# Residual stages of attention, convolution and feed-forward layers over 2048 tokens

A Trainium2 kernel in raw Bass, and a series of changes to it. Each change is traced through the code, then its result is given.

The kernel keeps 2048 tokens of width 128 in `X` and runs a list of stages that update it, with `XN`, `XNT`, `CTX` and one shared `arena` as working buffers. Each engine has a `Lane`, which records its steps and gives each counted step a number on that engine's semaphore; a later step names such tokens to wait for them, and a DMA adds 16 to the semaphore of its channel. Queries and keys are split into three bf16 parts by `split_turn`, and `heads_attention` gathers them from DRAM into two `QP`/`KP` slots, one group of four heads per slot. For each of 16 units the PE and VectorE find row maxima, which return through `m_dram` as three extra rows of `QP`; the scores then go to ScalarE for the exponential and back to the PE in `values`. The maxima of the next unit wait in `pending` and are issued between the scores of the current one, while `settle()` makes every lane wait for the last counted step of all lanes.

## The inputs

The reference program's inputs, by name, type and shape:

~~~text
L0_attn_input_data: float32 [1, 2048, 128]
L0_attn_qk: float32 [128, 128]
L0_attn_ov: float32 [128, 128]
L0_ffn_W: float32 [128, 128]
L0_ffn_b: float32 [128]
L0_ffn_V_r: float32 [128, 32]
L0_ffn_C: float32 [128, 32]
L1_attn_a: float32 [32, 64]
L1_attn_b: float32 [32, 64]
L1_attn_c: float32 [32, 64]
L1_ffn_w12: float32 [8, 512, 128]
L1_ffn_w3: float32 [8, 128, 256]
L1_ffn_gate_w: float32 [8, 128]
L2_attn_Wq: float32 [128, 128]
L2_attn_bq: float32 [128]
L2_attn_Wk: float32 [128, 128]
L2_attn_bk: float32 [128]
L2_attn_Wv: float32 [128, 128]
L2_attn_bv: float32 [128]
L2_attn_Wo: float32 [128, 128]
L2_attn_bo: float32 [128]
L2_ffn_w_gate: int32 [384, 128]
L2_ffn_w_up: int32 [384, 128]
L2_ffn_w_down: int32 [128, 384]
L3_attn_Wq: float32 [128, 128]
L3_attn_bq: float32 [128]
L3_attn_Wk: float32 [128, 128]
L3_attn_bk: float32 [128]
L3_attn_Wv: float32 [128, 128]
L3_attn_bv: float32 [128]
L3_attn_Wo: float32 [128, 128]
L3_attn_bo: float32 [128]
L3_ffn_q_w: float32 [128, 128]
L3_ffn_k_w: float32 [128, 128]
L3_ffn_v_w: float32 [128, 128]
L3_ffn_out_w: float32 [128, 128]
L3_ffn_gate_w: float32 [128, 128]
L3_ffn_gate_b: float32 [128]
L3_ffn_scale_w: float32 [16, 8]
L3_ffn_n1_g: float32 [128]
L3_ffn_n1_b: float32 [128]
L3_ffn_n2_g: float32 [128]
L3_ffn_n2_b: float32 [128]
L3_ffn_moe_gate_w: float32 [128, 8]
L3_ffn_moe_gate_b: float32 [8]
L3_ffn_w1: float32 [8, 128, 256]
L3_ffn_b1: float32 [8, 256]
L3_ffn_ln_g: float32 [8, 256]
L3_ffn_ln_b: float32 [8, 256]
L3_ffn_w2: float32 [8, 256, 128]
L3_ffn_b2: float32 [8, 128]
L3_ffn_res_scale: float32 [8]
~~~

## The kernel

This version passes the check below. Parts that the changes do not touch are left out, as marked.

~~~python
from contextlib import ExitStack
import numpy as np
import concourse.bass as bass
from concourse import mybir
F32 = mybir.dt.float32
BF16 = mybir.dt.bfloat16
I32 = mybir.dt.int32
U32 = mybir.dt.uint32
ALU = mybir.AluOpType
ACT = mybir.ActivationFunctionType
AX = mybir.AxisListType.X
P = 128
T = 2048
NT = T // P
CH = 512
NC = T // CH
TPC = CH // P
HEADS = 16
HD = P // HEADS
GH = 4
NG = HEADS // GH
SPLIT = 3
TERMS = SPLIT * SPLIT
KR = TERMS * HD
KM = KR + SPLIT
VW = 2 * HD
E = 8
H1 = 256
H2 = 384
NK = 32
KD = 64
CPK = P // NK
NEG = -1.0e30
EPS = 1e-5
EARLY = dict(ident=P, flip=P, mask_q=P, mask_k=P, qk=P, ov=P, w0T=P, b0=P, vrT=P, cT=P, gate1=E,
             wqkv2=3 * P, bqkv2=3 * P, wo2=P, bo2=P, cos2=NT * 16, sin2=NT * 16, iota=E,
             ka=KD, kab=KD, kc=NK)
LATE = dict(wqkv3=3 * P, bqkv3=3 * P, wo3=P, bo3=P, cos3=NT * 16, sin3=NT * 16,
            mqkv=3 * P, mout=P, mgate=P, mgateb=P, mscale=P, n1g=P, n1b=P, n2g=P, n2b=P,
            moeg=E, moeb=E, table=3 * H1 + P + 1)
def columns(names):
    at, out = 0, {}
    for name, n in names.items():
        out[name] = (at, at + n)
        at += n
    return out, at
EARLY_AT, EARLY_N = columns(EARLY)
LATE_AT, LATE_N = columns(LATE)
class Lane:
    def __init__(self, sem):
        self.sem, self.count, self.steps, self.waited = sem, 0, [], {}
    def wait(self, *tokens):
        for token in tokens:
            if token is None:
                continue
            sem, count = token
            if count > self.waited.get(id(sem), 0):
                self.waited[id(sem)] = count
                self.steps.append(lambda eng, s=sem, c=count: eng.wait_ge(s, c))
    def do(self, make, *after, mark=True):
        self.wait(*after)
        if not mark:
            self.steps.append(make)
            return None
        self.count += 1
        self.steps.append(lambda eng, m=make, s=self.sem: m(eng).then_inc(s, 1))
        return (self.sem, self.count)
    def last(self):
        return (self.sem, self.count) if self.count else None
    def dma(self, channel, out, in_, *after):
        self.wait(*after)
        channel[1] += 16
        self.steps.append(lambda eng, o=out, i=in_, s=channel[0]: eng.dma_start(o, i).then_inc(s, 16))
        return (channel[0], channel[1])
def build(nc, d, out, stages=range(12)):
    with ExitStack() as ctx:
        def sb(name, shape, dt=F32):
            return ctx.enter_context(nc.sbuf_tensor(name, shape, dt))
        def sem(name):
            return ctx.enter_context(nc.semaphore(name))
        X = sb("X", [P, NT, P])
        XN = sb("XN", [P, NT, P])
        XNT = sb("XNT", [P, T])
        CTX = sb("CTX", [P, NT, P])
        VA = sb("VA", [P, NT, HEADS, VW])
        ARENA = 24576
# ... lines 87 to 89 left out
        IDB = sb("IDB", [P, P], BF16)
        MQB = sb("MQB", [P, P], BF16)
        MKB = sb("MKB", [P, P], BF16)
        WEFF = sb("WEFF", [P, P])
# ... lines 94 to 110 left out
        ps = ctx.enter_context(nc.psum_tensor("ps", [P, 8 * CH], F32))
        k_dram = nc.dram_tensor("k_dram", (NK, P + T), F32, kind="Internal").ap()
        parts_dram = nc.dram_tensor("parts_dram", (2, SPLIT, NG, HD, GH * T), BF16, kind="Internal").ap()
        m_dram = nc.dram_tensor("m_dram", (2, 48, P), BF16, kind="Internal").ap()
        def bank(b, n=1):
            return ps[:, b * CH:(b + n) * CH]
        V, S, M, G, Y = (Lane(sem(n)) for n in ("vector_done", "scalar_done", "tensor_done", "gpsimd_done", "sync_done"))
        lanes = (V, S, M, G, Y)
        def channel(name):
            return [sem(name), 0]
# ... lines 121 to 128 left out
        def settle(*more):
            tokens = [lane.last() for lane in lanes]
            for lane in lanes:
                lane.wait(*tokens, *more)
        class Arena:
            def __init__(self, at=0):
                self.at = at
            def take(self, *shape):
                n = int(np.prod(shape))
                ap = arena[:, self.at:self.at + n]
                self.at += n
                assert self.at <= ARENA
                if len(shape) == 2:
                    ap = ap.rearrange("p (a b) -> p a b", a=shape[0])
                elif len(shape) == 3:
                    ap = ap.rearrange("p (a b c) -> p a b c", a=shape[0], b=shape[1])
                return ap
        def ep(name, rows=P):
            a, b = EARLY_AT[name]
            return early[0:rows, a:b]
        def lp(name, rows=P):
            a, b = LATE_AT[name]
            return early[0:rows, a:b]
        def bc(ap, n):
            return ap.unsqueeze(1).broadcast_to((ap.shape[0], n, ap.shape[1]))
        def bcl(ap, n):
            return ap.unsqueeze(len(ap.shape)).broadcast_to(tuple(ap.shape) + (n,))
        def tiles(ap, n=TPC):
            return ap.rearrange("p (a b) -> p a b", a=n)
        x_in = Y.dma(ch_x, X[:, :, :], d["x"].rearrange("(i p) d -> p i d", p=P))
# ... lines 159 to 163 left out
        IDF = sb("IDF", [P, P])
# ... lines 165 to 167 left out
        for lane in (V, S, M, G):
            lane.wait(x_in, early_in)
        def stats(src, width=P):
            seen = [V.do(lambda e, i=i: e.bn_stats(stat[:, i, :], src[:, i, :])) for i in range(NT)]
            for i in range(NT):
                done = V.do(lambda e, i=i: e.bn_aggr(mv[:, i, :], stat[:, i, :]), seen[i])
            root = S.do(lambda e: e.activation(sd[:, :], mv[:, :, 1], ACT.Sqrt, bias=eps[:, 0:1]), done, eps_set)
            return V.do(lambda e: e.reciprocal(rs[:, :], sd[:, :]), root)
        def normal(dst, src, ready):
            return [V.do(lambda e, i=i: e.tensor_scalar(dst[:, i, :], src[:, i, :], mv[:, i, 0:1], rs[:, i:i + 1],
                                                        ALU.subtract, ALU.mult), ready) for i in range(NT)]
        def turn(dst, src, made, banks=(0, 1)):
            out, free = [], [None, None]
            for c in range(NC):
                b = banks[c % 2]
                for i in range(TPC * c, TPC * c + TPC):
                    t = M.do(lambda e, i=i, b=b: e.transpose(bank(b)[:, (i % TPC) * P:(i % TPC + 1) * P],
                                                             src[:, i, :], IDF[:, :]), made[i], free[c % 2])
                lane = (S, V)[c % 2]
                if lane is S:
                    t = S.do(lambda e, b=b, c=c: e.activation(dst[:, c * CH:(c + 1) * CH], bank(b), ACT.Copy), t)
                else:
                    t = V.do(lambda e, b=b, c=c: e.tensor_copy(dst[:, c * CH:(c + 1) * CH], bank(b)), t)
                free[c % 2] = t
                out.append(t)
            return out
        def norm_turn():
            made = normal(XN, X, stats(X))
            return turn(XNT, XN, made)
        def token_product(weights, cols, ready, use, banks=(2, 3), lhs=XNT):
            n = CH // cols if cols <= P else 1
            free = [None, None]
            for k, i0 in enumerate(range(0, NT, n)):
                b = banks[k % 2]
                for i in range(i0, i0 + n):
                    t = M.do(lambda e, i=i, b=b, i0=i0: e.matmul(
                        bank(b)[:, (i - i0) * cols:(i - i0 + 1) * cols], lhs[:, i * P:(i + 1) * P], weights,
                        start=True, stop=True), ready[i // TPC], free[k % 2])
                free[k % 2] = use(i0, n, bank(b)[:, 0:n * cols], t)
            return free
        def lowrank_weight():
            t = M.do(lambda e: e.matmul(bank(0)[:, 0:P], ep("vrT", 32), ep("cT", 32), start=True, stop=True))
            return V.do(lambda e: e.tensor_tensor(WEFF[:, :], bank(0)[:, 0:P], ep("w0T"), ALU.add), t)
        def lowrank_ffn():
            turned = norm_turn()
            def add(i0, n, acc, t):
                xs = X[:, i0:i0 + n, :]
                t = V.do(lambda e: e.scalar_tensor_tensor(xs, tiles(acc, n), 0.5, xs, ALU.mult, ALU.add), t)
                V.do(lambda e: e.scalar_tensor_tensor(xs, bc(ep("b0"), n), 0.5, xs, ALU.mult, ALU.add), t)
                return t
            token_product(WEFF[:, :], P, turned, add)
            settle()
        def wide_attention():
            a = Arena()
            QT = a.take(T)
            prow = [a.take(T) for _ in range(2)]
            pT = [a.take(T) for _ in range(2)]
            AT = a.take(T)
# ... lines 226 to 291 left out
            turned = turn(AT, CTX, made)
            def add(i0, n, acc, t):
                xs = X[:, i0:i0 + n, :]
                return V.do(lambda e: e.tensor_tensor(xs, tiles(acc, n), xs, ALU.add), t)
            token_product(ep("ov"), P, turned, add, lhs=AT)
            settle()
        def conv_kernels():
            a = Arena()
            R = 2 * NK
            chain = a.take(KD, KD + 1)
            K = a.take(KD, R)
            KT = a.take(NK, KD)
            G2 = [a.take(NK, KD) for _ in range(2)]
            T2 = [a.take(NK, KD) for _ in range(2)]
            SQ = a.take(NK, NK)
# ... lines 307 to 350 left out
                    def power(h):
                        return K[0:KD, :, h]
                    def power_t(h):
                        return KT[0:KD, h, :]
                else:
                    g, gt = G2[n.bit_length() % 2], T2[n.bit_length() % 2]
                    def power(h, g=g):
                        return g[0:KD, h, :]
                    def power_t(h, gt=gt):
                        return gt[0:KD, h, :]
# ... lines 361 to 396 left out
        def convolution():
            a = Arena()
            U = a.take(NK, 2 * NT * CPK)
# ... lines 400 to 402 left out
            def load(h):
                src = bass.AP(tensor=k_dram.tensor, offset=h * (P + T) + 1, ap=[[1, P], [1, T]])
                loaded[h] = Y.dma(ch_toep[h % 4], toep[h % 4], src, read[h - 4] if h >= 4 else None)
# ... lines 406 to 439 left out
        def route(logits_made):
            best = [V.do(lambda e, i=i: e.max(top[:, i, :], lg[:, i, :]), *logits_made) for i in range(NT)]
            found = [V.do(lambda e, i=i: e.max_index(topi[:, i, :], top[:, i, :], lg[:, i, :]), best[i]) for i in range(NT)]
            idx = V.do(lambda e: e.tensor_copy(topf[:, :, :], topi[:, :, :]), *found)
            df, ex, den, p0, p1 = (small[:, 3 + k, :] for k in range(5))
            t = V.do(lambda e: e.tensor_tensor(df, top[:, :, 1], top[:, :, 0], ALU.subtract))
            t = S.do(lambda e: e.activation(ex, df, ACT.Exp), t)
            t = V.do(lambda e: e.tensor_scalar(den, ex, 1.0, None, ALU.add), t)
            t = V.do(lambda e: e.reciprocal(p0, den), t)
            return V.do(lambda e: e.tensor_tensor(p1, p0, ex, ALU.mult), t), idx, p0, p1
        def hidden(W1, W2col, ready, chunk, dst, freed, si, tilesn):
            done = []
            for k in range(tilesn):
# ... lines 453 to 465 left out
        def expert_ffn():
# ... lines 467 to 469 left out
            HT = [a.take(2 * E, CH) for _ in range(2)]
# ... lines 471 to 474 left out
            logits = []
            def keep(i0, n, acc, t):
                t = V.do(lambda e: e.tensor_copy(lg[:, i0:i0 + n, :], tiles(acc, n)), t)
                logits.append(t)
                return t
# ... lines 480 to 491 left out
            weights = V.do(lambda e: e.tensor_scalar(prob[:, :, :], prob[:, :, :], 0.5, None, ALU.mult), t)
            M.wait(w_in, logits[0])
            freed = {"h1": [None] * 2, "h2": [logits[0]] * 2, "dst": [None] * 2}
            ofree = [None] * 4
# ... lines 496 to 528 left out
        def quantised_ffn():
# ... lines 530 to 532 left out
            HT = [a.take(H2 // P, CH) for _ in range(2)]
# ... lines 534 to 536 left out
            scaled = V.do(lambda e: e.tensor_scalar(wf, wi.bitcast(I32), 1.0 / 127.0, None, ALU.mult), w_in)
            M.wait(scaled)
            freed = {"h1": [turned[2], turned[3]], "h2": [None] * 2, "dst": [None] * 2}
            ofree = [None] * 2
            for c in range(NC):
# ... lines 542 to 551 left out
                xs = X[:, TPC * c:TPC * c + TPC, :]
                ofree[c % 2] = V.do(lambda e, b=b, xs=xs: e.scalar_tensor_tensor(xs, tiles(bank(b)), 0.5, xs,
                                                                                 ALU.mult, ALU.add), t)
            settle()
        QKV = arena[:, 16384:16384 + NT * 384].rearrange("p (i n) -> p i n", i=NT)
        ROT = arena[:, 0:NT * 256].rearrange("p (i n) -> p i n", i=NT)
        rem = arena[:, 4096:4096 + 2 * CH].rearrange("p (a n) -> p a n", a=2)
        rot_t = [arena[:, 6144 + 2048 * k:6144 + 2048 * (k + 1)].rearrange("p (i g n) -> p i g n", i=NT, g=2 * NG)
                 for k in range(4)]
        packed = arena[:, 0:16384].bitcast(BF16).rearrange("p (w s h t) -> p w s h t", w=2, s=2, h=GH)
        QP, KP = packed[:, 0], packed[:, 1]
        PB = arena[:, 16384:24576].rearrange("p (n a t) -> p n a t", n=8, a=2)
        EV = sb("EV", [P, 2, CH])
        arena_tail = EV[:, :, :].rearrange("p a b -> p (a b)")
        def qkv(weights, bias, ready):
            out = []
            def keep(i0, n, acc, t):
                if bias is None:
                    t = V.do(lambda e: e.tensor_copy(QKV[:, i0, :], acc), t)
                else:
                    t = V.do(lambda e: e.tensor_tensor(QKV[:, i0, :], acc, bias, ALU.add), t)
                out.append(t)
                return t
            token_product(weights, 3 * P, ready, keep)
            one = G.do(lambda e: e.memset(VA[:, :, :, HD:VW], 1.0))
            v = S.do(lambda e: e.activation(VA[:, :, :, 0:HD], QKV[:, :, 2 * P:3 * P].rearrange(
                "p i (h d) -> p i h d", d=HD), ACT.Copy), *out)
            return out
        def rope(cos, sin, made):
            half = GH * HD // 2
            x = QKV[:, :, 0:2 * P].rearrange("p i (g a n) -> p i g a n", a=2, n=half)
            r = ROT[:, :, :].rearrange("p i (g a n) -> p i g a n", a=2, n=half)
# ... lines 584 to 594 left out
        def split_turn(src, made):
            free, rfree = [None, None], [None, None]
            out = []
            n = 0
            for w in range(2):
                for c in range(NC):
                    b = n % 2
                    for i in range(TPC * c, TPC * c + TPC):
                        t = M.do(lambda e, i=i, b=b, w=w: e.transpose(bank(4 + b)[:, (i % TPC) * P:(i % TPC + 1) * P],
                                                                      src[:, i, w * P:(w + 1) * P], IDF[:, :]),
                                 *made, free[b])
                    hi, mid, lo = (parts[:, w, k, c * CH:(c + 1) * CH] for k in range(SPLIT))
                    t = S.do(lambda e, b=b, hi=hi: e.activation(hi, bank(4 + b), ACT.Copy), t)
                    t = V.do(lambda e, b=b, hi=hi: e.tensor_tensor(rem[:, b, :], bank(4 + b), hi, ALU.subtract), t, rfree[b])
                    free[b] = t
                    t = S.do(lambda e, b=b, mid=mid: e.activation(mid, rem[:, b, :], ACT.Copy), t)
                    t = V.do(lambda e, b=b, mid=mid, lo=lo: e.tensor_tensor(lo, rem[:, b, :], mid, ALU.subtract), t)
                    rfree[b] = t
                    out.append(t)
                    n += 1
                out_w = [Y.dma(ch_parts, parts_dram[w, k].rearrange("g d (h t) -> (g d h) t", h=GH), parts[:, w, k, :], t)
                         for k in range(SPLIT)]
                out += out_w
            return out
        def heads_attention(scale, causal, stored):
            settle()
            ones = G.do(lambda e: e.memset(arena[64:96, 8192:16384], float(np.array([0x3F803F80], np.uint32).view(np.float32)[0])))
            zeroed = V.do(lambda e: e.memset(bank(4), 0.0))
            gathered = [None] * NG
            group_read = [None] * NG
            def gather(g):
                slot = g % 2
                if g >= 2:
                    G.wait(group_read[g - 2])
                for r in range(TERMS):
                    for dst, which, part in ((QP, 0, r // SPLIT), (KP, 1, r % SPLIT)):
                        gathered[g] = G.dma(ch_gather[slot], dst[HD * r:HD * (r + 1), slot, :, :].rearrange(
                            "p h t -> p (h t)"), parts_dram[which, part, g], ones, *stored)
            units = [(g, c) for g in range(NG) for c in range(NC)]
            m_ready = [None] * len(units)
            mfree = [None, None]
            misc_free = [None]
            pbfree = [None] * 8
            stfree = [None, None]
            avfree = [zeroed]
            evfree = [None, None]
            nm = 0
            later = []
            def maxima(u):
                g, c = units[u]
                slot = g % 2
                steps = []
                for hh in range(GH):
                    for qt in range(TPC):
                        i = TPC * c + qt
                        for kc in range(c + 1 if causal else NC):
                            diag = causal and kc == c
                            w = (qt + 1) * P if diag else CH
                            steps.append((hh, qt, i, kc, diag, w))
                def run(step, final):
                    nonlocal nm
                    hh, qt, i, kc, diag, w = step
                    b = nm % 2
                    nm += 1
                    t = M.do(lambda e: e.matmul(bank(5 + b)[:, 0:w], QP[0:KR, slot, hh, i * P:(i + 1) * P],
                                                KP[0:KR, slot, hh, kc * CH:kc * CH + w], start=True, stop=not diag),
                             gathered[g], mfree[b], mark=not diag)
                    if diag:
                        t = M.do(lambda e: e.matmul(bank(5 + b)[:, w - P:w], IDB[:, :], MQB[:, :], start=False, stop=True))
                    mfree[b] = t = V.do(lambda e: e.tensor_reduce(pm[:, u % 2, hh * TPC + qt, kc:kc + 1], bank(5 + b)[:, 0:w],
                                                                  AX, ALU.max), t)
                    if final:
                        finish(t)
                def finish(t):
                    n = c + 1 if causal else NC
                    k = u % 2
                    t = V.do(lambda e: e.tensor_reduce(mx[:, k, :], pm[:, k, :, 0:n], AX, ALU.max), t)
                    t = V.do(lambda e: e.tensor_scalar(nmb[:, k, 0:16], mx[:, k, :], -1.0, None, ALU.mult), t,
                             nmb_read[k])
                    t = V.do(lambda e: e.scalar_tensor_tensor(mr[:, k, :], mx[:, k, :], -1.0, nmb[:, k, 0:16],
                                                              ALU.mult, ALU.subtract), t)
                    t = V.do(lambda e: e.tensor_copy(nmb[:, k, 16:32], mr[:, k, :]), t)
                    t = V.do(lambda e: e.tensor_tensor(nmb[:, k, 32:48], mr[:, k, :], nmb[:, k, 16:32], ALU.subtract), t)
                    def rows(t=t):
                        tr = M.do(lambda e: e.transpose(bank(7).bitcast(BF16)[0:48, 0:P], nmb[:, k, :], IDB[:, :]),
                                  t, misc_free[0])
                        nmb_read[k] = tr
                        cp = V.do(lambda e: e.tensor_copy(mt[:, k, :], bank(7).bitcast(BF16)[0:48, 0:P]), tr, mt_read[k])
                        misc_free[0] = cp
                        mt_read[k] = Y.dma(ch_mo[k], m_dram[k], mt[:, k, :], cp, m_ready[u - 2] if u >= 2 else None)
                        m_ready[u] = Y.dma(ch_m[k], QP[KR:KM, slot, :, c * CH:(c + 1) * CH],
                                           m_dram[k].rearrange("(a h q) t -> a h (q t)", a=SPLIT, h=GH), mt_read[k])
                    later.append([3, rows])
                return [lambda s=s, f=k == len(steps) - 1: run(s, f) for k, s in enumerate(steps)]
            nmb_read = [None, None]
            mt_read = [None, None]
            def tick(everything=False):
                for item in list(later):
                    item[0] -= 1
                    if item[0] <= 0 or everything:
                        later.remove(item)
                        item[1]()
            gather(0)
            gather(1)
            for step in maxima(0):
                step()
            tick(True)
            def batches(c):
                n = TPC * (c + 1) if causal else NT
                return [(j, j + 1) for j in range(0, n, 2)]
            LEAD = 8
            pending = []
            pending_unit = 0
            nst, npb, nev = 0, 0, 0
            waiting = None
            def values(items, g, c, u, last):
                for jj in range(2):
                    for j, hh, pb, off, t_exp in items[jj]:
                        t = M.do(lambda e, j=j, hh=hh, pb=pb, off=off, jj=jj: e.matmul(
                            bank(4)[32 * hh:32 * hh + VW, off:CH], VA[:, j, GH * g + hh, :], PB[:, pb, jj, off:CH],
                            start=j == 0, stop=last and jj == 1, tile_position=(0, 32 * hh)),
                            t_exp, avfree[0] if j == 0 else None)
                        if jj == 1:
                            pbfree[pb] = t
                    yield
                if last:
                    k = u % 2
                    cp = S.do(lambda e: e.activation(EV[:, k, :], bank(4), ACT.Copy), t, evfree[k])
                    avfree[0] = cp
                    def turn_out():
                        for q in range(TPC):
                            tr = M.do(lambda e, q=q: e.transpose(bank(7)[:, q * P:(q + 1) * P], EV[:, k, q * P:(q + 1) * P],
                                                                 IDF[:, :]), cp, misc_free[0])
                        evfree[k] = tr
                        seen = bank(7).rearrange("p (n w) -> p n w", w=32)
                        r = V.do(lambda e: e.reciprocal(rd[:, :], seen[:, :, HD]), tr)
                        misc_free[0] = V.do(lambda e: e.tensor_tensor(
                            CTX[:, TPC * c:TPC * c + TPC, 32 * g:32 * g + 32].rearrange("p q (h d) -> p q h d", d=HD),
                            bank(7).rearrange("p (q h w) -> p q h w", q=TPC, h=GH)[:, :, :, 0:HD],
                            bcl(rd[:, :].rearrange("p (q h) -> p q h", q=TPC), HD), ALU.mult), r)
                    later.append([3, turn_out])
            for u, (g, c) in enumerate(units):
                slot = g % 2
                if c == 0 and 1 <= g < NG - 1:
                    gather(g + 1)
                todo = batches(c)
                slots = len(todo) * GH
                if pending_unit < u + 1 < len(units):
                    pending = pending + maxima(u + 1)
                    pending_unit = u + 1
                s = 0
                for bi, (j0, j1) in enumerate(todo):
                    items = ([], [])
                    for hh in range(GH):
                        k = nst % 2
                        nst += 1
                        pb = npb % 8
                        npb += 1
                        offs = [max(0, (j - TPC * c) * P) if causal else 0 for j in (j0, j1)]
                        for jj, j in enumerate((j0, j1)):
                            off = offs[jj]
                            diag = causal and j >= TPC * c
                            t = M.do(lambda e, j=j, jj=jj, off=off, hh=hh, k=k, diag=diag, slot=slot, c=c: e.matmul(
                                bank(2 * k + jj)[:, off:CH], KP[0:KM, slot, hh, j * P:(j + 1) * P],
                                QP[0:KM, slot, hh, c * CH + off:(c + 1) * CH], start=True, stop=not diag),
                                m_ready[u], stfree[k], gathered[g], mark=not diag)
                            if diag:
                                t = M.do(lambda e, jj=jj, off=off, k=k: e.matmul(
                                    bank(2 * k + jj)[:, off:off + P], IDB[:, :], MKB[:, :], start=False, stop=True))
                        group_read[g] = t
                        if offs == [0, 0]:
                            t = S.do(lambda e, k=k, pb=pb: e.activation(
                                PB[:, pb, :, :], bank(2 * k, 2).rearrange("p (a t) -> p a t", a=2), ACT.Exp, scale=scale),
                                t, pbfree[pb])
                        else:
                            for jj in range(2):
                                t = S.do(lambda e, jj=jj, k=k, pb=pb, off=offs[jj]: e.activation(
                                    PB[:, pb, jj, off:CH], bank(2 * k + jj)[:, off:CH], ACT.Exp, scale=scale),
                                    t, pbfree[pb])
                        stfree[k] = t
                        items[0].append((j0, hh, pb, offs[0], t))
                        items[1].append((j1, hh, pb, offs[1], t))
                        left = slots - LEAD - s
                        n = -(-len(pending) // left) if left > 0 else len(pending)
                        for _ in range(min(n, len(pending))):
                            pending.pop(0)()
                        s += 1
                        if waiting is not None and hh in (1, 2):
                            next(waiting, None)
                        tick()
                    if waiting is not None:
                        for _ in waiting:
                            pass
                    waiting = values(items, g, c, u, bi == len(todo) - 1)
            for _ in waiting:
                pass
            tick(True)
            tick(True)
            settle()
        def project_out(weights, bias, into):
            turned = turn(XNT, CTX, [None] * NT)
            token_product(weights, P, turned, into)
        def rope_attention(wqkv, bqkv, wo, bo, cos, sin, causal):
            turned = norm_turn()
            made = qkv(wqkv, bqkv, turned)
            rotated = rope(cos, sin, made)
            stored = split_turn(ROT, rotated)
            heads_attention(1.0 / float(np.sqrt(HD)), causal, stored[-1:])
            def add(i0, n, acc, t):
                xs = X[:, i0:i0 + n, :]
                t = V.do(lambda e: e.tensor_tensor(xs, tiles(acc, n), xs, ALU.add), t)
                V.do(lambda e: e.tensor_tensor(xs, xs, bc(bo, n), ALU.add), t)
                return t
            project_out(wo, bo, add)
            settle()
        def sigmoid(dst, src, ready):
            return S.do(lambda e: e.activation(dst, src, ACT.Sigmoid), ready)
        def gated_block():
            turned = norm_turn()
            made = qkv(lp("mqkv"), None, turned)
            prod = arena[:, 6144:6144 + NT * P].rearrange("p (i n) -> p i n", i=NT)
            zs = arena[:, 8192:8192 + NT * HEADS]
            t = V.do(lambda e: e.tensor_tensor(prod, QKV[:, :, 0:P], bc(lp("mscale"), NT), ALU.mult), *made)
            t = V.do(lambda e: e.tensor_reduce(zs, prod.rearrange("p i (g d h) -> p (i g) h d", g=NG, h=GH), AX, ALU.add), t)
            t = sigmoid(zs, zs, t)
            t = V.do(lambda e: e.tensor_scalar(zs, zs, 2.0, None, ALU.mult), t)
            z4 = zs.rearrange("p (i g h) -> p i g h", g=NG, h=GH)
            for g in range(NG):
                q4 = QKV[:, :, 32 * g:32 * g + 32].rearrange("p i (d h) -> p i d h", h=GH)
                zb = z4[:, :, g, :].unsqueeze(2).broadcast_to((P, NT, HD, GH))
                u = V.do(lambda e, q4=q4, zb=zb: e.tensor_tensor(q4, q4, zb, ALU.mult), t)
            t = u
            stored = split_turn(QKV, [t])
            heads_attention(1.0 / float(np.sqrt(HD)), False, stored[-1:])
            Y.dma(ch_w, arena[:, 0:E * H1], d["w1"])
            w_in = Y.dma(ch_w, arena[:, E * H1:2 * E * H1], d["w2"])
            gated = []
            GO = arena[:, 6144:6144 + NT * P].rearrange("p (i n) -> p i n", i=NT)
            def gate(i0, n, acc, t):
                dst = GO[:, i0:i0 + n, :]
                t = V.do(lambda e: e.tensor_tensor(dst, tiles(acc, n), bc(lp("mgateb"), n), ALU.add), t)
                u = sigmoid(dst, dst, t)
                gated.append(V.do(lambda e: e.tensor_tensor(dst, dst, CTX[:, i0:i0 + n, :], ALU.mult), u))
                return t
            project_out(lp("mgate"), None, gate)
            settle()
            turned = turn(XNT, GO, [None] * NT)
            def add(i0, n, acc, t):
                return V.do(lambda e: e.tensor_tensor(CTX[:, i0:i0 + n, :], tiles(acc, n), XN[:, i0:i0 + n, :],
                                                      ALU.add), t)
            token_product(lp("mout"), P, turned, add)
            settle()
            made = normal(XN, CTX, stats(CTX))
            t = V.do(lambda e: e.tensor_tensor(XN[:, :, :], XN[:, :, :], bc(lp("n1g"), NT), ALU.mult), *made)
            t = V.do(lambda e: e.tensor_tensor(XN[:, :, :], XN[:, :, :], bc(lp("n1b"), NT), ALU.add), t)
            turned = turn(XNT, XN, [t] * NT)
            for i in range(NT):
                t = M.do(lambda e, i=i: e.matmul(bank(2)[:, i * E:(i + 1) * E], XNT[:, i * P:(i + 1) * P], lp("moeg"),
                                                 start=True, stop=True), turned[i // TPC])
            t = V.do(lambda e: e.tensor_tensor(lg[:, :, :], tiles(bank(2)[:, 0:NT * E], NT), bc(lp("moeb"), NT), ALU.add), t)
            routed, idx, p0, p1 = route([t])
            wsum, chosen = small[:, 8, :], small[:, 9, :]
            t_w = V.do(lambda e: e.tensor_tensor(wsum, p0, p1, ALU.add), routed)
            t = V.do(lambda e: e.tensor_tensor(chosen, topf[:, :, 0], topf[:, :, 1], ALU.max), idx)
            t = V.do(lambda e: e.tensor_tensor(prob[:, :, :], iota[:, :].unsqueeze(1).broadcast_to((P, NT, E)),
                                               bcl(chosen, E), ALU.is_equal), t)
            a = Arena(2 * E * H1)
            w1 = arena[:, 0:E * H1]
            w2 = arena[:, E * H1:2 * E * H1].rearrange("p (k n) -> p k n", k=2)
            HS = a.take(NT, H1)
            TW = 3 * H1 + P + 1
            TS = a.take(NT, TW)
            OHT = sb(f"OHT{len(made_tables)}", [E, T])  if not made_tables else made_tables[0]
            if not made_tables:
                made_tables.append(OHT)
            free = [None, None]
            for c in range(NC):
                b = 3 + c % 2
                for i in range(TPC * c, TPC * c + TPC):
                    u = M.do(lambda e, i=i, b=b: e.transpose(bank(b)[0:E, (i % TPC) * P:(i % TPC + 1) * P], prob[:, i, :],
                                                             IDF[:, :]), t, free[c % 2])
                free[c % 2] = S.do(lambda e, b=b, c=c: e.activation(OHT[:, c * CH:(c + 1) * CH], bank(b)[0:E, :], ACT.Copy), u)
            settle(w_in)
            hfree, tfree = [None] * 2, None
            for i in range(NT):
# ... lines 880 to 883 left out
                tfree = S.do(lambda e, i=i: e.activation(TS[:, i, :], bank(4, 2)[:, 0:TW], ACT.Copy), t)
                acc = tfree
                for q in range(4):
                    t = M.do(lambda e, i=i, q=q: e.matmul(bank(q), XNT[:, i * P:(i + 1) * P], w1[:, q * CH:(q + 1) * CH],
                                                          start=True, stop=True), hfree[q // 2])
                    for s in range(2):
                        ex = 2 * q + s
                        src = TS[:, i, 0:H1] if ex == 0 else HS[:, i, :]
                        acc = V.do(lambda e, i=i, ex=ex, q=q, s=s, src=src: e.scalar_tensor_tensor(
                            HS[:, i, :], bank(q)[:, s * H1:(s + 1) * H1], prob[:, i, ex:ex + 1], src,
                            ALU.mult, ALU.add), t, acc)
                    if q % 2:
                        hfree[q // 2] = acc
            settle()
            ready = stats(HS)
            made = normal(HS, HS, ready)
            banks_free, ofree = [None, None], [None, None]
            HTt = [EV[:, 0, :], EV[:, 1, :]]
            htread = [None, None]
            gel = []
            for c in range(NC):
                hs = HS[:, TPC * c:TPC * c + TPC, :]
                ts = TS[:, TPC * c:TPC * c + TPC, :]
                t = V.do(lambda e, hs=hs, ts=ts: e.tensor_tensor(hs, hs, ts[:, :, H1:2 * H1], ALU.mult), *made)
                t = V.do(lambda e, hs=hs, ts=ts: e.tensor_tensor(hs, hs, ts[:, :, 2 * H1:3 * H1], ALU.add), t)
                gel.append(S.do(lambda e, hs=hs: e.activation(hs, hs, ACT.Gelu), t))
            for i in range(NT):
                k = i % 2
                for s in range(2):
                    t = M.do(lambda e, i=i, s=s, k=k: e.transpose(bank(k)[:, s * P:(s + 1) * P], HS[:, i, s * P:(s + 1) * P],
                                                                  IDF[:, :]), gel[i // TPC], banks_free[k])
                banks_free[k] = cp = S.do(lambda e, k=k: e.activation(HTt[k][:, 0:2 * P], bank(k)[:, 0:2 * P], ACT.Copy),
                                          t, htread[k])
                for half in range(2):
# ... lines 918 to 931 left out
                acc = V.do(lambda e, i=i: e.scalar_tensor_tensor(CTX[:, i, :], CTX[:, i, :], wsum[:, i:i + 1], XN[:, i, :],
                                                                 ALU.mult, ALU.add), acc)
            V.wait(acc)
            made = normal(XN, CTX, stats(CTX))
            t = V.do(lambda e: e.tensor_tensor(XN[:, :, :], XN[:, :, :], bc(lp("n2g"), NT), ALU.mult), *made)
# ... lines 937 to 941 left out
        def load_late():
            if not late:
                settle()
                late.append(Y.dma(ch_late, early[:, 0:LATE_N], d["late"]))
                settle(late[0])
# ... lines 947 to 971 left out
        stored = Y.dma(ch_out, out.rearrange("(i p) d -> p i d", p=P), X[:, :, :])
        Y.wait(stored)
        block = ctx.enter_context(nc.Block())
        for lane, engine in ((V, block.vector), (S, block.scalar), (M, block.tensor), (G, block.gpsimd), (Y, block.sync)):
            def program(eng, lane=lane):
                for step in lane.steps:
                    step(eng)
            engine(program)
def pack(names, arrays):
    total = sum(names.values())
    out = np.zeros((P, total), np.float32)
    at = 0
    for name, n in names.items():
        a = arrays[name]
        assert a.shape[1] == n, name
        out[:a.shape[0], at:at + n] = a
        at += n
    return out
def constants():
# ... lines 991 to 998 left out
    def tile(a):
        a = np.repeat(a.astype(f), GH, axis=1)
        return a.reshape(NT, P, GH * HD // 2).transpose(1, 0, 2).reshape(P, NT * GH * HD // 2)
    return dict(ident=np.eye(P, dtype=f), flip=np.eye(P, dtype=f)[::-1], mask_q=np.where(k > q, f(NEG), f(0)), mask_k=np.where(q > k, f(NEG), f(0)),
                iota=np.tile(np.arange(E, dtype=f), (P, 1)), cos2=tile(np.cos(ang2)), sin2=tile(np.sin(ang2)),
                cos3=tile(np.cos(ang3)), sin3=tile(np.sin(ang3)))
def by_group(a, pairs=False):
    a = np.asarray(a)
    lead = a.shape[:-1]
    a = a.reshape(lead + (NG, GH, HD))
    if pairs:
        a = np.concatenate([a[..., 0::2], a[..., 1::2]], -1)
    return np.swapaxes(a, -1, -2).reshape(lead + (P,))
def layout(i):
    c = constants()
    def rep(a):
        return np.broadcast_to(np.asarray(a).reshape(1, -1), (P, np.asarray(a).size))
# ... lines 1016 to 1044 left out
def kernel(**inputs):
    import concourse.bacc as bacc
    from concourse.bass_utils import run_bass_kernel_spmd
    arrays = {k: np.ascontiguousarray(v) for k, v in layout({k: np.asarray(v) for k, v in inputs.items()}).items()}
    nc = bacc.Bacc("TRN2", target_bir_lowering=False, num_devices=1)
    aps = {k: nc.dram_tensor(f"in_{k}", v.shape, mybir.dt.from_np(v.dtype), kind="ExternalInput").ap()
           for k, v in arrays.items()}
    out = nc.dram_tensor("out_x", (T, P), F32, kind="ExternalOutput").ap()
    build(nc, aps, out)
    r = run_bass_kernel_spmd(nc, [{f"in_{k}": v for k, v in arrays.items()}], core_ids=[0])
    return r.results[0]["out_x"].reshape(1, T, P)
~~~

## The check

Each version is built for the chip and then run in the instruction-level simulator with its race detector on. The run must end, and the outputs must be finite and agree with the reference within bounds. A version can fail by a data race (a PSUM bank conflict among them), a semaphore race, a deadlock, NaN or inf, wrong values, a read of memory that it has not written, or a refusal by the build. The simulator fills memory that was never written with NaN and refuses most reads of bytes that still belong to an earlier tile.

## Change 1, to the kernel above

~~~diff
--- before.py
+++ after.py
@@ -625,10 +625,10 @@
             def gather(g):
                 slot = g % 2
                 if g >= 2:
-                    G.wait(group_read[g - 2])
+                    Y.wait(group_read[g - 2])
                 for r in range(TERMS):
                     for dst, which, part in ((QP, 0, r // SPLIT), (KP, 1, r % SPLIT)):
-                        gathered[g] = G.dma(ch_gather[slot], dst[HD * r:HD * (r + 1), slot, :, :].rearrange(
+                        gathered[g] = Y.dma(ch_gather[slot], dst[HD * r:HD * (r + 1), slot, :, :].rearrange(
                             "p h t -> p (h t)"), parts_dram[which, part, g], ones, *stored)
             units = [(g, c) for g in range(NG) for c in range(NC)]
             m_ready = [None] * len(units)
~~~

The DMAs in `gather`, and the wait on `group_read[g - 2]` in front of them, move from the GpSimd queue to the Sync queue, which also carries the `m_dram` transfers. Two things are to be checked: whether no wait now on `Y` depends on a DMA queued behind it, and whether every gather still follows `ones`, `stored` and the last reads of its `QP`/`KP` slot.

`Lane.do` and `Lane.dma` return a token when they record a counted step or a DMA, and a wait can only be built from a token already returned. `gather(2)` is recorded at group 1, chunk 0, and `Y.wait(group_read[0])` names the last score matmul of group 0. The `M` steps up to that matmul wait on `gathered` and `m_ready` tokens of DMAs that stand in front of this wait on `Y`. `gather(3)` with `group_read[1]` stands the same way at group 2, chunk 0. No wait on `Y` needs a transfer behind it.

Each of the 18 DMAs of a gather goes through `self.wait(*after)` on its own lane first, so `ones` and `stored` are now awaited on `Y`. `stored[-1:]` is the count after all six `ch_parts` transfers, which takes all of their increments. A slot's readers are the maxima and score matmuls of group `g - 2`; the last score is the last of them on `M`, and the Trainium skill ("TensorE: Matmul & The Clock Gate") says matmuls complete in program order. The slot is free when it is overwritten.

Verdict: it passes the check.

Result: the version passed the check.

## Change 2, on top of change 1

~~~diff
--- before.py
+++ after.py
@@ -632,13 +632,16 @@
                             "p h t -> p (h t)"), parts_dram[which, part, g], ones, *stored)
             units = [(g, c) for g in range(NG) for c in range(NC)]
             m_ready = [None] * len(units)
-            mfree = [None, None]
-            misc_free = [None]
+            mfree = [None] * 3
             pbfree = [None] * 8
             stfree = [None, None]
             avfree = [zeroed]
             evfree = [None, None]
-            nm = 0
+            turns = 0
+            def take():
+                nonlocal turns
+                turns += 1
+                return turns % 3
             later = []
             def maxima(u):
                 g, c = units[u]
@@ -652,10 +655,8 @@
                             w = (qt + 1) * P if diag else CH
                             steps.append((hh, qt, i, kc, diag, w))
                 def run(step, final):
-                    nonlocal nm
                     hh, qt, i, kc, diag, w = step
-                    b = nm % 2
-                    nm += 1
+                    b = take()
                     t = M.do(lambda e: e.matmul(bank(5 + b)[:, 0:w], QP[0:KR, slot, hh, i * P:(i + 1) * P],
                                                 KP[0:KR, slot, hh, kc * CH:kc * CH + w], start=True, stop=not diag),
                              gathered[g], mfree[b], mark=not diag)
@@ -676,11 +677,11 @@
                     t = V.do(lambda e: e.tensor_copy(nmb[:, k, 16:32], mr[:, k, :]), t)
                     t = V.do(lambda e: e.tensor_tensor(nmb[:, k, 32:48], mr[:, k, :], nmb[:, k, 16:32], ALU.subtract), t)
                     def rows(t=t):
-                        tr = M.do(lambda e: e.transpose(bank(7).bitcast(BF16)[0:48, 0:P], nmb[:, k, :], IDB[:, :]),
-                                  t, misc_free[0])
+                        b = take()
+                        narrow = bank(5 + b).bitcast(BF16)[0:48, 0:P]
+                        tr = M.do(lambda e: e.transpose(narrow, nmb[:, k, :], IDB[:, :]), t, mfree[b])
                         nmb_read[k] = tr
-                        cp = V.do(lambda e: e.tensor_copy(mt[:, k, :], bank(7).bitcast(BF16)[0:48, 0:P]), tr, mt_read[k])
-                        misc_free[0] = cp
+                        mfree[b] = cp = V.do(lambda e: e.tensor_copy(mt[:, k, :], narrow), tr, mt_read[k])
                         mt_read[k] = Y.dma(ch_mo[k], m_dram[k], mt[:, k, :], cp, m_ready[u - 2] if u >= 2 else None)
                         m_ready[u] = Y.dma(ch_m[k], QP[KR:KM, slot, :, c * CH:(c + 1) * CH],
                                            m_dram[k].rearrange("(a h q) t -> a h (q t)", a=SPLIT, h=GH), mt_read[k])
@@ -688,6 +689,7 @@
                 return [lambda s=s, f=k == len(steps) - 1: run(s, f) for k, s in enumerate(steps)]
             nmb_read = [None, None]
             mt_read = [None, None]
+            rd_read = [None]
             def tick(everything=False):
                 for item in list(later):
                     item[0] -= 1
@@ -722,15 +724,17 @@
                     cp = S.do(lambda e: e.activation(EV[:, k, :], bank(4), ACT.Copy), t, evfree[k])
                     avfree[0] = cp
                     def turn_out():
+                        b = take()
+                        turned = bank(5 + b)
                         for q in range(TPC):
-                            tr = M.do(lambda e, q=q: e.transpose(bank(7)[:, q * P:(q + 1) * P], EV[:, k, q * P:(q + 1) * P],
-                                                                 IDF[:, :]), cp, misc_free[0])
+                            tr = M.do(lambda e, q=q: e.transpose(turned[:, q * P:(q + 1) * P], EV[:, k, q * P:(q + 1) * P],
+                                                                 IDF[:, :]), cp, mfree[b])
                         evfree[k] = tr
-                        seen = bank(7).rearrange("p (n w) -> p n w", w=32)
-                        r = V.do(lambda e: e.reciprocal(rd[:, :], seen[:, :, HD]), tr)
-                        misc_free[0] = V.do(lambda e: e.tensor_tensor(
+                        seen = turned.rearrange("p (n w) -> p n w", w=32)
+                        r = V.do(lambda e: e.reciprocal(rd[:, :], seen[:, :, HD]), tr, rd_read[0])
+                        mfree[b] = rd_read[0] = V.do(lambda e: e.tensor_tensor(
                             CTX[:, TPC * c:TPC * c + TPC, 32 * g:32 * g + 32].rearrange("p q (h d) -> p q h d", d=HD),
-                            bank(7).rearrange("p (q h w) -> p q h w", q=TPC, h=GH)[:, :, :, 0:HD],
+                            turned.rearrange("p (q h w) -> p q h w", q=TPC, h=GH)[:, :, :, 0:HD],
                             bcl(rd[:, :].rearrange("p (q h) -> p q h", q=TPC), HD), ALU.mult), r)
                     later.append([3, turn_out])
             for u, (g, c) in enumerate(units):
@@ -751,6 +755,9 @@
                         pb = npb % 8
                         npb += 1
                         offs = [max(0, (j - TPC * c) * P) if causal else 0 for j in (j0, j1)]
+                        left = slots - LEAD - s
+                        n = min(-(-len(pending) // left) if left > 0 else len(pending), len(pending))
+                        s += 1
                         for jj, j in enumerate((j0, j1)):
                             off = offs[jj]
                             diag = causal and j >= TPC * c
~~~

Banks 5 to 7 become one rotation handed out by `take()`, `rd` gets its own token `rd_read`, and a pacing computation of `left`, `n` and `s` is added before the scores. Two things are to be checked: whether each bank's next writer waits for its last reader through `mfree[b]`, and whether `pending` still empties early enough for `m_ready` to be set before each unit's scores.

`take()` returns `turns % 3`, so `run`, `rows` and `turn_out` go round banks 5, 6 and 7. Each puts `mfree[b]` on its first PE step and then stores the last VectorE reader there: `tensor_reduce`, the `tensor_copy` into `mt`, or the `tensor_tensor` into `CTX`, which itself waits for `r`. That store is made before another `take()`, so the next writer of the bank finds the last reader's token. `rd` belongs to no bank; `rd_read[0]` carries its last reader, and the next `reciprocal` waits for it.

The new lines add 1 to `s`, and the old block below still recomputes `n`, pops and adds 1, so `s` grows by 2 per head. In slot i of 32 the second `left` is 23 - 2i, which is 1 at slot 11, and everything left in `pending` is issued there. With 24, 16 and 8 slots this happens at slots 7, 3 and 0. `rows` starts at 3 and is ticked in that slot and the two after it, so `m_ready[u + 1]` is set by slot 13 of 32 or slot 2 of 8, inside unit `u`.

Verdict: it passes the check.

Result: the version passed the check.

## Change 3, on top of change 2

~~~diff
--- before.py
+++ after.py
@@ -689,7 +689,6 @@
                 return [lambda s=s, f=k == len(steps) - 1: run(s, f) for k, s in enumerate(steps)]
             nmb_read = [None, None]
             mt_read = [None, None]
-            rd_read = [None]
             def tick(everything=False):
                 for item in list(later):
                     item[0] -= 1
@@ -731,8 +730,8 @@
                                                                  IDF[:, :]), cp, mfree[b])
                         evfree[k] = tr
                         seen = turned.rearrange("p (n w) -> p n w", w=32)
-                        r = V.do(lambda e: e.reciprocal(rd[:, :], seen[:, :, HD]), tr, rd_read[0])
-                        mfree[b] = rd_read[0] = V.do(lambda e: e.tensor_tensor(
+                        r = V.do(lambda e: e.reciprocal(rd[:, :], seen[:, :, HD]), tr)
+                        mfree[b] = V.do(lambda e: e.tensor_tensor(
                             CTX[:, TPC * c:TPC * c + TPC, 32 * g:32 * g + 32].rearrange("p q (h d) -> p q h d", d=HD),
                             turned.rearrange("p (q h w) -> p q h w", q=TPC, h=GH)[:, :, :, 0:HD],
                             bcl(rd[:, :].rearrange("p (q h) -> p q h", q=TPC), HD), ALU.mult), r)
@@ -768,6 +767,8 @@
                             if diag:
                                 t = M.do(lambda e, jj=jj, off=off, k=k: e.matmul(
                                     bank(2 * k + jj)[:, off:off + P], IDB[:, :], MKB[:, :], start=False, stop=True))
+                            for _ in range((n + 1) // 2 if jj == 0 else n // 2):
+                                pending.pop(0)()
                         group_read[g] = t
                         if offs == [0, 0]:
                             t = S.do(lambda e, k=k, pb=pb: e.activation(
@@ -781,12 +782,7 @@
                         stfree[k] = t
                         items[0].append((j0, hh, pb, offs[0], t))
                         items[1].append((j1, hh, pb, offs[1], t))
-                        left = slots - LEAD - s
-                        n = -(-len(pending) // left) if left > 0 else len(pending)
-                        for _ in range(min(n, len(pending))):
-                            pending.pop(0)()
-                        s += 1
-                        if waiting is not None and hh in (1, 2):
+                        if waiting is not None and hh in (1, 3):
                             next(waiting, None)
                         tick()
                     if waiting is not None:
~~~

The token `rd_read` is dropped, the `pending` steps are issued after each half of a score pair, and `values` advances at heads 1 and 3. Two things are to be checked: whether each `reciprocal` into `rd` is ordered after the previous `turn_out`'s read of `rd`, and whether all `pending` steps are issued in time for `m_ready` to be set before the next unit's scores.

`turn_out` writes `rd` with `reciprocal` and reads it with `tensor_tensor`. The `reciprocal` now waits only for `tr`, and the transposes behind `tr` wait for `cp` and for `mfree[b]` of the bank just taken. In unit 15 the test `pending_unit < u + 1 < len(units)` is false, since 16 < 16 fails, so no `maxima` steps exist. Unit 14's `turn_out` is issued during unit 15, and unit 15's by `tick(True)` after the loop, with no `take()` between them.

The two use different banks, so `mfree[b]` is a VectorE step older than unit 14's `tensor_tensor`. `cp` hangs on PE and ScalarE work that does not wait for that step. `V` has nothing in between, and last waited for `r`. The Trainium skill ("VectorE: DVE Perf Modes") says the flush between ops is no data-visibility fence, so queue order does not stand in for the missing wait.

The pops hold: `(n + 1) // 2` plus `n // 2` is `n`, and `left` is 1 at slot 23 of 32 and 0 at slot 0 of 8. The write of `rd` races with the earlier read.

Verdict: it fails with a data race.

Result: the version failed with a data race.

~~~text
RaceCondition: Single-core race (core 0)
WRITE(rd) without proper synchronization with prior op READ(rd) which is DVE instruction #2307, but this WRITE is only synchronized with DVE instructions through #2306.
Prior Instruction I-4665 : DVE TensorTensor wait:S[vector_done]>=2306 out=[dt.float32@CTX_set+1120:[[2048, 128], [128, 4], [1, 32]]] in=[dt.float32@ps_set+3584:[[4096, 128], [32, 16], [1, 8]], dt.float32@rd_set:[[16, 128], [1, 16], [0, 8]]] op=AluOpType.mult  update:S[vector_done]++1
Current Instruction I-4667 : DVE Reciprocal wait:S[tensor_done]>=4343 out=[dt.float32@rd_set:[[16, 128], [1, 16]]] in=[dt.float32@ps_set+2568:[[4096, 128], [32, 16]]]  update:S[vector_done]++1
~~~

## Change 4, to the kernel above

~~~diff
--- before.py
+++ after.py
@@ -826,21 +826,21 @@
             t = u
             stored = split_turn(QKV, [t])
             heads_attention(1.0 / float(np.sqrt(HD)), False, stored[-1:])
-            Y.dma(ch_w, arena[:, 0:E * H1], d["w1"])
-            w_in = Y.dma(ch_w, arena[:, E * H1:2 * E * H1], d["w2"])
+            w_in = Y.dma(ch_w, arena[:, 0:E * H1], d["w1"])
+            w_in2 = Y.dma(ch_w, arena[:, E * H1:2 * E * H1], d["w2"])
             gated = []
-            GO = arena[:, 6144:6144 + NT * P].rearrange("p (i n) -> p i n", i=NT)
             def gate(i0, n, acc, t):
-                dst = GO[:, i0:i0 + n, :]
+                dst = XN[:, i0:i0 + n, :]
                 t = V.do(lambda e: e.tensor_tensor(dst, tiles(acc, n), bc(lp("mgateb"), n), ALU.add), t)
                 u = sigmoid(dst, dst, t)
-                gated.append(V.do(lambda e: e.tensor_tensor(dst, dst, CTX[:, i0:i0 + n, :], ALU.mult), u))
+                gated.append(V.do(lambda e: e.tensor_tensor(XN[:, i0:i0 + n, :], XN[:, i0:i0 + n, :],
+                                                            CTX[:, i0:i0 + n, :], ALU.mult), u))
                 return t
             project_out(lp("mgate"), None, gate)
             settle()
-            turned = turn(XNT, GO, [None] * NT)
+            turned = turn(XNT, XN, [None] * NT)
             def add(i0, n, acc, t):
-                return V.do(lambda e: e.tensor_tensor(CTX[:, i0:i0 + n, :], tiles(acc, n), XN[:, i0:i0 + n, :],
+                return V.do(lambda e: e.tensor_tensor(CTX[:, i0:i0 + n, :], tiles(acc, n), X[:, i0:i0 + n, :],
                                                       ALU.add), t)
             token_product(lp("mout"), P, turned, add)
             settle()
~~~

The gate result moves from `GO` to `XN`, the output projection adds `X` instead of `XN`, and the `w1` and `w2` loads get separate tokens, `w_in` and `w_in2`. Two things are to be checked: whether the operand added into `CTX` is the one the reference adds, and whether both loads on `ch_w` are complete before any matmul reads `w1` or `w2`.

The kernel above adds `XN`, written by `normal(XN, X, stats(X))`. Here `gate` overwrites `XN`, and `add` takes `X`, which this block has not changed. The two differ wherever a row of `X` enters with a mean other than 0. That concerns values, which are compared once the run has ended; the wait below is met earlier.

Let `ch_w` stand at c. `w_in` is c + 16 and `w_in2` is c + 32. The `w2` call passes no token after its operands, so `Y` issues both loads with no wait between them. The Trainium skill ("DMA: Bandwidth & Descriptors") says a DMA's increments come from engines that finish independently, and that a second DMA in flight on one semaphore can fill the first one's count: 8 from `w1` and 8 from `w2` also make c + 16.

`settle(w_in)` puts c + 16 on every lane, so the wait can pass while part of `w1` is still landing, ahead of the matmuls on `w1[:, q * CH:(q + 1) * CH]`. A second fault is that it names no count for `w2`. The lanes meet the ambiguous wait before either weight is read.

Verdict: it fails with a semaphore race.

Result: the version failed with a semaphore race.

~~~text
SemaphoreRace: Activation (I-16561) waits for semaphore $109 stage_weights_in >= 112, which can be met by SP (I-41800) (incremented it to 112) and also by SP (I-41801) (incremented it to 128): on hardware the wait may pass after either.
~~~

## Change 5, on top of change 2

~~~diff
--- before.py
+++ after.py
@@ -625,10 +625,10 @@
             def gather(g):
                 slot = g % 2
                 if g >= 2:
-                    Y.wait(group_read[g - 2])
+                    G.wait(group_read[g - 2])
                 for r in range(TERMS):
                     for dst, which, part in ((QP, 0, r // SPLIT), (KP, 1, r % SPLIT)):
-                        gathered[g] = Y.dma(ch_gather[slot], dst[HD * r:HD * (r + 1), slot, :, :].rearrange(
+                        gathered[g] = G.dma(ch_gather[slot], dst[HD * r:HD * (r + 1), slot, :, :].rearrange(
                             "p h t -> p (h t)"), parts_dram[which, part, g], ones, *stored)
             units = [(g, c) for g in range(NG) for c in range(NC)]
             m_ready = [None] * len(units)
@@ -768,6 +768,8 @@
                             if diag:
                                 t = M.do(lambda e, jj=jj, off=off, k=k: e.matmul(
                                     bank(2 * k + jj)[:, off:off + P], IDB[:, :], MKB[:, :], start=False, stop=True))
+                            for _ in range((n + 1) // 2 if jj == 0 else n // 2):
+                                pending.pop(0)()
                         group_read[g] = t
                         if offs == [0, 0]:
                             t = S.do(lambda e, k=k, pb=pb: e.activation(
@@ -781,12 +783,7 @@
                         stfree[k] = t
                         items[0].append((j0, hh, pb, offs[0], t))
                         items[1].append((j1, hh, pb, offs[1], t))
-                        left = slots - LEAD - s
-                        n = -(-len(pending) // left) if left > 0 else len(pending)
-                        for _ in range(min(n, len(pending))):
-                            pending.pop(0)()
-                        s += 1
-                        if waiting is not None and hh in (1, 2):
+                        if waiting is not None and hh in (1, 3):
                             next(waiting, None)
                         tick()
                     if waiting is not None:
~~~

The gathers return to the GpSimd queue, the `pending` steps are issued after each half of a score pair, and `values` advances at heads 1 and 3. Two things are to be checked: whether `gather` overwrites a `QP`/`KP` slot only after its last reader in `group_read`, and whether the moved steps are all issued before the next unit's scores need `m_ready`.

The readers of a slot are the matmuls of `maxima` and of the scores. The steps for a unit are issued during the unit before it, or ahead of the loop for unit 0, so they precede that unit's scores on `M`. In a group's last unit the popped steps belong to the next group and read the other slot. `group_read[g]` takes the second score's token, since `run` keeps its own `t`. `gather(2)` is recorded once group 0's four units are done, and `G.wait(group_read[g - 2])` precedes its 18 DMAs on `G`. Matmuls complete in program order, so this one count covers every reader.

`n` is computed before the scores and capped at `len(pending)`, and `(n + 1) // 2` plus `n // 2` pops are exactly `n`. `s` now grows by 1 per head. `left` is `slots - 8 - s`: it reaches 1 at slot 23 of 32, 15 of 24 and 7 of 16, and is 0 at slot 0 of 8, and there everything goes. `rows` runs two slots later, so `m_ready[u + 1]` is set by slot 25 of 32 or slot 2 of 8, before the next unit's scores.

Verdict: it passes the check.

Result: the version passed the check.

## Change 6, to the kernel above

~~~diff
--- before.py
+++ after.py
@@ -774,12 +774,7 @@
                         stfree[k] = t
                         items[0].append((j0, hh, pb, offs[0], t))
                         items[1].append((j1, hh, pb, offs[1], t))
-                        left = slots - LEAD - s
-                        n = -(-len(pending) // left) if left > 0 else len(pending)
-                        for _ in range(min(n, len(pending))):
-                            pending.pop(0)()
-                        s += 1
-                        if waiting is not None and hh in (1, 2):
+                        if waiting is not None and hh in (1, 3):
                             next(waiting, None)
                         tick()
                     if waiting is not None:
~~~

The block that computes `left` and `n` and pops `pending` is removed from the head loop, and `values` advances at heads 1 and 3 instead of 1 and 2. Two things are to be checked: whether each unit's `maxima` steps are issued and its `m_ready` set before its scores, and whether `pbfree` is set before each `PB` slot is written again.

Ahead of the loop the steps of `maxima(0)` are called and `tick(True)` runs their `rows`, which sets `m_ready[0]`. The steps of units 1 to 15 only enter `pending`, and the removed `pending.pop(0)()` was what called them. So `finish` and `rows` do not happen for them, `m_ready[1]` to `m_ready[15]` stay `None`, and `Lane.wait` skips `None`.

Unit 1's scores still read `QP[0:KM, slot, hh, ...]`, 75 rows by 512 columns. `gather` fills 9 × 8 = 72 rows; rows 72 to 74 were the `m_dram` transfer's. In `rope_attention`, slot 0 of `QP` lies over `ROT`, `arena[:, 0:4096]`, so those rows hold old fp32 words read as bf16 halves. A low half is raw mantissa bits, and where the eight bf16 exponent bits are all ones and the fraction is not zero, it is a NaN.

`values` sets `pbfree[pb]` in its second part, resumed at head 3 of the next batch. A batch uses 4 of 8 `PB` slots, so reuse comes one batch later, and that place holds. With 3 rows of 256 such words per head, the score matmul very likely takes a non-finite operand from `arena`.

Verdict: it produces NaN or inf.

Result: the version produced NaN or inf.

~~~text
NonfiniteError: arena has 1 nan elements, 0.002604166666666667%
~~~
